# A change to a kernel

A Trainium2 kernel in raw Bass. Each change is traced through the code before it is run; then its result is given, and at the end why.

## The inputs

From the reference program:

~~~python
kernel_name = 'mk_lm_tower_d1_tok_ids512_r4_daef56'
~~~

The reference program's inputs, by name, type and shape:

~~~text
x: int32 [16, 256]
fside_BS_position: float32 [16, 256]
L0_tok_embeddings: float32 [3072, 128]
L0_tok_centers: float32 [3072]
L0_tok_log_variances: float32 [3072]
L0_attn_W_DQ: float32 [128, 64]
L0_attn_W_UQ: float32 [64, 256]
L0_attn_W_QR: float32 [64, 256]
L0_attn_W_DKV: float32 [128, 128]
L0_attn_W_UK: float32 [128, 64]
L0_attn_W_UV: float32 [128, 128]
L0_attn_W_KR: float32 [128, 64]
L0_attn_W_VR: float32 [128, 512]
L0_attn_W_O: float32 [512, 128]
L0_attn_q_ln_w: float32 [64]
L0_attn_kv_ln_w: float32 [128]
L0_attn_q_head_norm_w: float32 [64]
L0_attn_k_head_norm_w: float32 [64]
L0_ffn_w1: float32 [64, 128, 256]
L0_ffn_b1: float32 [64, 256]
L0_ffn_w2: float32 [64, 256, 128]
L0_ffn_b2: float32 [64, 128]
L0_ffn_router_w: float32 [128, 64]
L0_ffn_router_b: float32 [64]
~~~

## The kernel

This version passes the check below. Parts that the changes do not touch are left out, as marked.

~~~python
from contextlib import ExitStack
from dataclasses import dataclass
import numpy as np
import concourse.bass as bass
from concourse import mybir
F32 = mybir.dt.float32
F32R = mybir.dt.float32r
I32 = mybir.dt.int32
ACT = mybir.ActivationFunctionType
ALU = mybir.AluOpType
AX = mybir.AxisListType
P = 128
BATCH, SEQ, DIM = 16, 256, 128
TOKENS = BATCH * SEQ
# ... lines 15 to 19 left out
HEADS, KV, HD, DN, DR = 8, 2, 64, 32, 32
GROUP = HEADS // KV
# ... lines 22 to 50 left out
NH = HEADS + KV
LOW_AT, MIDDLE_AT, HIGH_AT = 34816, 53760, 135680
def after(eng, sem, value):
    if not isinstance(value, int) or value > 0:
        eng.wait_ge(sem, value)
def hold(eng, sem, value):
    eng.wait_ge(sem, value)
    if not isinstance(value, int):
# ... lines 59 to 78 left out
def in_range(t, n):
    return not isinstance(t, int) or 0 <= t < n
def lm_tower(nc, tok, pos, emb, centers, logvar, w_dq, w_uq, w_qr, w_dkv, w_uk, w_uv, w_kr, w_vr, w_o,
# ... lines 82 to 85 left out
    with ExitStack() as whole:
        scattered = whole.enter_context(nc.semaphore("scattered"))
        rows_back = [whole.enter_context(nc.semaphore(f"rows_back{q}")) for q in range(TILES // QUAD)]
        def keep(name, shape, dt=F32):
            return whole.enter_context(nc.sbuf_tensor(name, shape, dt))
# ... lines 91 to 96 left out
        with ExitStack() as attention:
            def part(name, shape, dt=F32):
                return attention.enter_context(nc.sbuf_tensor(name, shape, dt))
            w = {
                "latent": part("w_latent", [P, C_COLS]),
                "q": part("w_q", [P, GROUP, KV, HD]),
                "kv": part("w_kv", [P, KV * DN + KV * HD]),
                "out": part("w_out", [P, GROUP, DIM]),
                "q_in": part("wq_in", [P, GROUP, KV, HD]),
                "kv_in": part("wkv_in", [P, KV * DN + KV * HD]),
                "vr_in": part("vr_in", [P, GROUP, KV, HD]),
# ... lines 108 to 111 left out
                "cos": part("cos2", [P, SEQ // P, DR]),
                "sin": part("sin2", [P, SEQ // P, DR]),
            }
            causal = part("causal", [P, P])
# ... lines 116 to 121 left out
            with ExitStack() as tower:
# ... lines 123 to 128 left out
                spent, flag_of = embed_by_block(nc, tok, pos, centers, logvar, emb, e, ident, ones, ones_row, causal,
# ... lines 130 to 132 left out
            with ExitStack() as mid:
                qk = mid.enter_context(nc.sbuf_tensor("qk", [P, TILES, NH, HD], F32))
                v_all = mid.enter_context(nc.sbuf_tensor("v_all", [P, TILES, KV * HD], F32))
                rms = mid.enter_context(nc.sbuf_tensor("rms", [P, TILES, NH], F32))
                qkn = mid.enter_context(nc.sbuf_tensor("qkn", [P, 2, NH, HD], F32))
                v_s = mid.enter_context(nc.sbuf_tensor("v_s", [P, 2, 2, KV * HD], F32))
                q_t = mid.enter_context(nc.sbuf_tensor("q_t", [P, 2, GROUP, P], F32))
                k_t = mid.enter_context(nc.sbuf_tensor("k_t", [P, 2, SEQ], F32))
                neg_max = mid.enter_context(nc.sbuf_tensor("neg_max", [P, 4, HEADS], F32))
                rowsum = mid.enter_context(nc.sbuf_tensor("rowsum", [P, 4, HEADS], F32))
                rinv = mid.enter_context(nc.sbuf_tensor("rinv", [P, 4, HEADS], F32))
# ... lines 144 to 164 left out
                router, qk_normed, y_ready, mv_copied = attend(
                    nc, block, mid, h, ident, causal, w["out"], w["k_scale"], qk, v_all, rms, rms_ready, res_added,
                    tile_copied, qkn, v_s, q_t, k_t, neg_max, rowsum, rinv, mv, make_router, *last_heads)
# ... lines 168 to 170 left out
def load_attention(sp, w, loaded, w_dq, w_uq, w_qr, w_dkv, w_uk, w_uv, w_kr, w_vr, w_o, q_ln, kv_ln, q_hn, k_hn,
# ... lines 172 to 182 left out
    for lat in (slice(0, LQ), slice(LQ, 2 * LQ)):
        load(w["qln"][lat, :], q_ln.rearrange("(p a) -> p a", a=1))
    load(w["kvln"][:], kv_ln.rearrange("(p a) -> p a", a=1))
    for g in range(KV):
        heads_of = slice(g * GROUP, (g + 1) * GROUP)
        cols = slice(heads_of.start * DN, heads_of.stop * DN)
        wide = slice(heads_of.start * HD, heads_of.stop * HD)
        rows = slice(g * HD, (g + 1) * HD)
        load(w["vr_in"][:, :, g, :], w_vr[:, wide].rearrange("k (j d) -> k j d", d=HD))
        load(w["out"][rows, :, :], w_o[wide, :].rearrange("(j d) n -> d j n", d=HD))
        for lat in (slice(0, LQ), slice(LQ, 2 * LQ)):
            load(w["q_in"][lat, :, g, 0:DN], w_uq[:, cols].rearrange("k (j n) -> k j n", n=DN))
            load(w["q_in"][lat, :, g, DN:HD], w_qr[:, cols].rearrange("k (j n) -> k j n", n=DR))
        load(w["hn"][rows, 0:1], q_hn.rearrange("(p a) -> p a", a=1))
        load(w["hn"][rows, 1:2], k_hn.rearrange("(p a) -> p a", a=1))
    for c in range(2):
        at = slice(c * half, (c + 1) * half)
# ... lines 200 to 202 left out
def embed_buffers(nc, ctx):
    def sb(name, shape):
        return ctx.enter_context(nc.sbuf_tensor(name, shape, F32))
# ... lines 206 to 210 left out
def embed_by_block(nc, tok, pos, centers, logvar, emb, e, ident, ones, ones_row, causal, npos, wsum, rsum, source, flag,
# ... lines 212 to 215 left out
    with ExitStack() as ctx:
        def sb(name, shape, dt=F32):
            return ctx.enter_context(nc.sbuf_tensor("b_" + name, shape, dt))
        def sem(name):
            handle = ctx.enter_context(nc.semaphore("b_" + name))
            numbers.append(handle.num)
            return handle
# ... lines 223 to 234 left out
        earlier = sb("earlier", [P, P])
# ... lines 236 to 261 left out
        ps_g = ctx.enter_context(nc.psum_tensor("b_ps_g", [P, 4, 512], F32))
        ps_a = ctx.enter_context(nc.psum_tensor("b_ps_a", [P, 512], F32))
        ps_b = ctx.enter_context(nc.psum_tensor("b_ps_b", [P, 512], F32))
# ... lines 265 to 301 left out
        block = ctx.enter_context(nc.Block(name="by_block"))
        edges_at = slice(BLOCKS, BLOCKS + 3 * BLOCKS)
# ... lines 304 to 306 left out
        def _(sp):
            sp.dma_start(tok_rows[:], tok.rearrange("b (t p) -> (b t) p", p=P)).then_inc(rows_in, 16)
            sp.dma_start(pos_rows[:], pos.rearrange("b (t p) -> (b t) p", p=P)).then_inc(rows_in, 16)
            sp.dma_start(tok_all[:], tok.rearrange("(a b) s -> a (b s)", a=1).broadcast_to([BLOCKS, TOKENS])
# ... lines 311 to 314 left out
            sp.dma_start(by_slot[0:SPILL, :].rearrange("(s p) d -> p s d", p=P),
                         zeros[:].unsqueeze(1).broadcast_to([P, SLOT_TILES, P])).then_inc(cleared, 16)
            sp.dma_start(table[:], emb.rearrange("(c p) d -> p c d", p=P)).then_inc(table_in, 16)
            load_weights(sp)
            for to, row in ((e["cent"], centers), (e["neg_prec"], logvar)):
                sp.dma_start(to[:], row.rearrange("(a n) -> a n", a=1).broadcast_to([P, CENTERS])
                             ).then_inc(wide_in, 16)
            sp.wait_ge(scattered, 16 * TILES)
            for i in range(LOADS):
                at = slice(i * QUAD * P, (i + 1) * QUAD * P)
                sp.dma_start(gauss_s[:, i * QUAD:(i + 1) * QUAD, :],
                             by_slot[at, :].rearrange("(s p) d -> p s d", p=P)).then_inc(slots_in[i], 16)
            for i in range(LOADS):
                at = slice(i * QUAD * P, (i + 1) * QUAD * P)
# ... lines 329 to 333 left out
        def _(pool):
# ... lines 335 to 348 left out
            pool.affine_select(out=goes_on[:], in_=ones[:, 0:1].unsqueeze(2).broadcast_to([P, BLOCKS, TILES]),
# ... lines 350 to 352 left out
            pool.affine_select(out=causal[:], in_=zeros[:], compare_op=ALU.is_ge, fill=MASKED, base=0,
# ... lines 354 to 390 left out
        def _(dve):
            mark, settle, link = chain(dve, step_done, 0)
            def over_blocks(of_tiles):
                return of_tiles.unsqueeze(1).broadcast_to([P, BLOCKS, TILES])
            def over_tiles(of_blocks):
                return of_blocks.unsqueeze(2).broadcast_to([P, BLOCKS, TILES])
            def find_block(quads):
                for q in quads:
                    at = slice(q * QUAD * P, (q + 1) * QUAD * P)
# ... lines 400 to 403 left out
            dve.scalar_tensor_tensor(out=abs_rows[:], in0=tok_f[:], scalar=CHR_JUMP, in1=pos_rows[:],
                                     op0=ALU.mult, op1=ALU.add).then_inc(abs_ready, 1)
# ... lines 406 to 419 left out
            dve.tensor_reduce(counts[:], own[:], AX.X, ALU.add).then_inc(counted, 1)
            dve.wait_ge(masks, 3)
            link(dve.tensor_tensor_scan(rank[:].rearrange("p b t -> p (b t)"),
                                        goes_on[:].rearrange("p b t -> p (b t)"),
                                        own[:].rearrange("p b t -> p (b t)"), 0.0, ALU.mult, ALU.add))
            find_block(range(QUADS // 2, QUADS))
            dve.wait_ge(based, 1)
            link(dve.tensor_tensor(rank[:], rank[:], over_tiles(ps_b[:, 0:BLOCKS]), ALU.add))
            link(dve.tensor_tensor(rank[:], rank[:], own[:], ALU.mult))
            link(dve.tensor_reduce(place[:], rank[:].rearrange("p b t -> p t b"), AX.X, ALU.add))
            dve.tensor_scalar(known[:], place[:], 1.0, None, ALU.is_ge)
            link(dve.scalar_tensor_tensor(out=slot[:], in0=tokpos[:, 0, :], scalar=float(SLOTS), in1=place[:],
                                          op0=ALU.mult, op1=ALU.add))
            dve.scalar_tensor_tensor(out=held[:], in0=place[:], scalar=float(SLOTS), in1=known[:], op0=ALU.is_le,
                                     op1=ALU.mult)
            link(dve.scalar_tensor_tensor(out=slot[:], in0=slot[:], scalar=-1.0, in1=spill[:], op0=ALU.add,
                                          op1=ALU.subtract))
            link(dve.tensor_tensor(slot[:], slot[:], held[:], ALU.mult))
            link(dve.tensor_tensor(slot[:], slot[:], spill[:], ALU.add))
# ... lines 439 to 470 left out
            dve.tensor_tensor(edge_diag[:], ident[0:BLOCKS, 0:BLOCKS].unsqueeze(1).broadcast_to([BLOCKS, 3, BLOCKS]),
                              edges[:].unsqueeze(2).broadcast_to([BLOCKS, 3, BLOCKS]), ALU.mult
# ... lines 473 to 481 left out
            link(dve.scalar_tensor_tensor(out=far[:], in0=own[:], scalar=MASKED, in1=far[:], op0=ALU.mult, op1=ALU.add))
# ... lines 483 to 551 left out
def embed_general(nc, e, h, ident, npos, wsum_out, rsum_out, source, mixed_rows, stored, flag_of, spent):
# ... lines 553 to 555 left out
    with ExitStack() as ctx:
        def sb(name, shape, dt=F32):
            return ctx.enter_context(nc.sbuf_tensor("g_" + name, shape, dt))
        def sem(name):
            return ctx.enter_context(nc.semaphore("g_" + name))
# ... lines 561 to 567 left out
        ps_t = [ctx.enter_context(nc.psum_tensor(f"g_ps_t{k}", [P, PC, P], F32)) for k in range(PARTS)]
        ps_h = ctx.enter_context(nc.psum_tensor("g_ps_h", [P, 2, 512], F32))
# ... lines 570 to 582 left out
        block = ctx.enter_context(nc.Block(name="g_embed"))
# ... lines 584 to 629 left out
        def _(dve):
# ... lines 631 to 642 left out
            def step(t, r):
# ... lines 644 to 652 left out
                if not isinstance(t, int) or t >= 3:
# ... lines 654 to 690 left out
def front(nc, block, signals, h, ident, ones, w, w_loaded, wsum, rsum, source, mixed_rows, stored, rows_back, qk, v_all,
# ... lines 692 to 697 left out
    K_NOPE, V_AT = slice(0, KV * DN), slice(KV * DN, KV * (DN + HD))
    W_RES = slice(C_KR, C_COLS)
    RES_COLS = C_COLS - C_KR
    KR_AT, RES_AT = slice(0, KV * DR), slice(KV * DR, RES_COLS)
    KV_COLS = KV * (DN + HD)
    SS_KV, SS_Q = 2 * P, 2 * P + QUAD
    with ExitStack() as ctx:
        def sb(name, shape, dt=F32):
            return ctx.enter_context(nc.sbuf_tensor("p_" + name, shape, dt))
        def sem(name):
            return signals.enter_context(nc.semaphore("p_" + name))
        vr_t = sb("vr_t", [P, GROUP, DIM])
# ... lines 710 to 730 left out
        sq = sb("sq", [P, 4, NH, HD])
        hs = sb("hs", [P, 2, QUAD, NH])
        h_root = sb("h_root", [P, QUAD, NH])
        ps_xkv = ctx.enter_context(nc.psum_tensor("p_ps_xkv", [P, 512], F32))
        ps_cqs = ctx.enter_context(nc.psum_tensor("p_ps_cqs", [P, 512], F32))
        ps_rkv = ctx.enter_context(nc.psum_tensor("p_ps_rkv", [P, SLOTS_OF, 512], F32))
        ps_q = ctx.enter_context(nc.psum_tensor("p_ps_q", [P, SLOTS_OF, 512], F32))
# ... lines 738 to 762 left out
        def both(n):
            first = tile_of(n)
            return slice(first, first + 3, 2)
        def both_in_quad(n):
            return slice(ORDER[n % QUAD], ORDER[n % QUAD] + 3, 2)
# ... lines 768 to 776 left out
        def sum_up(dve, n):
            if in_range(n, TILES):
                dve.wait_ge(squared, n + 2)
                dve.tensor_reduce(hs[:, n // QUAD % 2, both_in_quad(n), :], sq[:, n % 4:n % 4 + 2], AX.X, ALU.add
                                  ).then_inc(head_sums, 2)
        def head_means(dve, q):
            if in_range(q, QUADS):
                b = q % 2
                dve.wait_ge(head_sums, (q + 1) * QUAD)
                dve.scalar_tensor_tensor(out=hs[:, b, :, 0:HEADS], in0=hs[:, b, :, 0:HEADS], scalar=1.0 / HD,
                                         in1=eps_q[:, b].unsqueeze(2).broadcast_to([P, QUAD, HEADS]),
                                         op0=ALU.mult, op1=ALU.add)
                dve.tensor_scalar(hs[:, b, :, HEADS:NH], hs[:, b, :, HEADS:NH], 1.0 / HD, RMS_EPS, ALU.mult,
                                  ALU.add).then_inc(hs_ready, 1)
# ... lines 791 to 805 left out
        def _(act):
# ... lines 807 to 834 left out
            def copy_tile(n):
                if in_range(n, TILES):
# ... lines 837 to 841 left out
                    act.activation(qk[:, t, 0:HEADS, :], ps_q[:, b, :].rearrange("p (n d) -> p n d", d=HD), ACT.Copy)
                    act.wait_ge(kv_ready, n // QUAD + 1)
                    act.wait_ge(res_added, n + 1)
                    act.activation(qk[:, t, HEADS:NH, 0:DN], k_nope, ACT.Copy, scale=rms_of)
                    act.activation(qk[:, t, HEADS:NH, DN:HD], k_rope, ACT.Copy)
# ... lines 847 to 869 left out
        def _(dve):
            mark, settle, link = chain(dve, dve_step, 0)
            def statistics(q):
                if in_range(q, QUADS):
                    b, at = q % 2, slice(q * QUAD, (q + 1) * QUAD)
# ... lines 875 to 881 left out
                    dve.tensor_tensor(var_eps[:, b], mean_var[:, b, :, 1], eps_w[:, at], ALU.add
# ... lines 883 to 890 left out
            def latent_means(q):
                if in_range(q, QUADS):
                    after(dve, hs_ready, q - 1)
                    dve.wait_ge(ss_ready, q + 1)
                    dve.tensor_scalar(eps_q[:, q % 2], ps_cqs[:, SS_Q:SS_Q + QUAD], RMS_EPS / LQ, RMS_EPS * RMS_EPS,
                                      ALU.mult, ALU.add)
                    dve.tensor_scalar(kv_mean[:], ps_cqs[:, SS_KV:SS_KV + QUAD], 1.0 / LKV, RMS_EPS, ALU.mult, ALU.add
# ... lines 898 to 902 left out
            def residual(n):
                if in_range(n, TILES):
                    t = tile_of(n)
                    dve.wait_ge(products, n + 1)
                    dve.scalar_tensor_tensor(out=h[:, t, :], in0=h[:, t, :], scalar=rsum[:, t:t + 1],
                                             in1=ps_rkv[:, n % SLOTS_OF, RES_AT], op0=ALU.mult, op1=ALU.add
                                             ).then_inc(res_added, 1)
            def rotate(n):
                if in_range(n, TILES):
                    parity = tile_of(n) % 2
                    pair = qk[:, both(n)]
                    cos = w["cos"][:, parity:parity + 1, :].unsqueeze(1).broadcast_to([P, 2, NH, DR])
                    sin = w["sin"][:, parity:parity + 1, :].unsqueeze(1).broadcast_to([P, 2, NH, DR])
                    after(dve, roped, n)
                    dve.wait_ge(tile_copied, n + 2)
                    dve.tensor_tensor(turned_sin[:, :, :, 0:half], pair[:, :, :, DN + half:HD], sin[:, :, :, 0:half],
                                      ALU.mult)
                    dve.tensor_tensor(turned_sin[:, :, :, half:DR], pair[:, :, :, DN:DN + half], sin[:, :, :, half:DR],
                                      ALU.mult)
                    link(dve.tensor_tensor(turned_cos[:], pair[:, :, :, DN:HD], cos, ALU.mult))
                    dve.tensor_tensor(pair[:, :, :, DN:HD], turned_cos[:], turned_sin[:], ALU.add).then_inc(roped, 2)
# ... lines 924 to 931 left out
            dve.scalar_tensor_tensor(out=w["k_scale"][:], in0=w["hn"][:, 0:1], scalar=float(HD) ** -0.5,
# ... lines 933 to 963 left out
        def _(pe):
            pe.wait_ge(w_loaded, 16 * LOADS_OF_ATTENTION)
            for j in range(GROUP):
                last = pe.transpose(ps_q[:, 0, j * P:(j + 1) * P], w["vr_in"][:, j].rearrange("k g d -> k (g d)"),
                                    ident[:])
            last.then_inc(vr_turned, 1)
            pe.wait_ge(vr_copied, 1)
            for j in range(GROUP):
                last = pe.matmul(ps_rkv[:, 0, 0:DIM], vr_t[:, j, :], w["out"][:, j, :], start=(j == 0),
                                 stop=(j == GROUP - 1))
            last.then_inc(m_ready, 1)
            def turn_x(q):
                if in_range(q, QUADS):
                    pe.wait_ge(x_normed, q + 1)
                    after(pe, c_copied, q)
                    for k in range(QUAD):
                        last = pe.transpose(ps_xkv[:, k * P:(k + 1) * P], xn[:, k, :], ident[:])
                    last.then_inc(x_turned, 1)
            def latents(q):
                if in_range(q, QUADS):
                    pe.wait_ge(x_copied, q + 1)
                    after(pe, kv_mean_ready, q)
                    for g in range(2):
                        pe.matmul(ps_cqs[g * LQ:(g + 1) * LQ, 0:2 * P], w["latent"][:, C_Q:C_KV],
                                  x_t[:, q % 2, g * 2 * P:(g + 1) * 2 * P], start=True, stop=True)
                    pe.matmul(ps_xkv[:], w["latent"][:, C_KV:C_KR], x_t[:, q % 2], start=True, stop=True
                              ).then_inc(c_ready, 1)
            def sums(q):
                if in_range(q, QUADS):
                    pe.wait_ge(c_copied, q + 1)
                    for k in range(QUAD):
                        pe.matmul(ps_cqs[:, SS_KV + k:SS_KV + k + 1], ckv_sq[:, k * P:(k + 1) * P], ones[:, 0:1], start=True, stop=True)
                    for k in range(2):
                        last = pe.matmul(ps_cqs[:, SS_Q + k:SS_Q + k + 3:2], cq_sq[:, k * P:(k + 1) * P], halves[:],
                                         start=True, stop=True)
                    last.then_inc(ss_ready, 1)
            def pair(n):
                if in_range(n, TILES):
                    b = n // QUAD % 2
                    if n == 0:
                        pe.wait_ge(w_ready, 1)
                    pe.wait_ge(c_copied, n // QUAD + 1)
                    after(pe, tile_copied, n + 2 - SLOTS_OF)
                    for m in range(2):
                        k = ORDER[(n + m) % QUAD]
                        rows = slice(m * LQ, (m + 1) * LQ)
                        pe.matmul(ps_q[:, (n + m) % SLOTS_OF, :], cq_t[rows, b, k % 2 * P:(k % 2 + 1) * P],
                                  w["q"][rows].rearrange("k j g d -> k (j g d)"), start=True, stop=True)
                    for m in range(2):
                        k, slot = ORDER[(n + m) % QUAD], (n + m) % SLOTS_OF
                        at = slice(k * P, (k + 1) * P)
                        pe.matmul(ps_rkv[:, slot, 0:RES_COLS], x_t[:, b, at], w["latent"][:, W_RES], start=True,
                                  stop=True)
                        pe.matmul(ps_rkv[:, slot, RES_COLS:RES_COLS + KV_COLS], ckv_t[:, b, at], w["kv"][:],
                                  start=True, stop=True).then_inc(products, 1)
            turn_x(0)
            for s in range(QUADS + 1):
                first = (s - 1) * QUAD
                pair(first)
                latents(s)
                pair(first + 2)
                sums(s)
                turn_x(s + 1)
        def last_head_sums(dve):
            sum_up(dve, TILES - 2)
            head_means(dve, QUADS - 1)
        def last_head_roots(act):
            root_heads(act, QUADS - 1)
        def last_head_rms(dve):
            head_rms(dve, QUADS - 1)
        return last_head_sums, last_head_roots, last_head_rms
def attend(nc, block, signals, h, ident, causal, w_out, k_scale, qk, v_all, rms, rms_ready, res_added, tile_copied, qkn, v_s, q_t,
           k_t, neg_max, rowsum, rinv, mv, make_router, last_head_sums, last_head_roots, last_head_rms):
    UNITS = 2 * BATCH
    FIRST_EXPS = 5
    with ExitStack() as ctx:
        def sb(name, shape, dt=F32):
            return ctx.enter_context(nc.sbuf_tensor(name, shape, dt))
        def sem(name):
            return signals.enter_context(nc.semaphore(name))
        sm = sb("sm", [P, 4, HEADS, SEQ])
        p_t = sb("p_t", [P, 2, HEADS, P])
        o_t = sb("o_t", [P, GROUP, P])
        stats = sb("a_stats", [P, 6])
        mv_ring = sb("a_mv_ring", [P, 4, 2])
        ps_qy = ctx.enter_context(nc.psum_tensor("ps_qy", [P, GROUP, P], F32))
        ps_ko = ctx.enter_context(nc.psum_tensor("ps_ko", [P, GROUP, P], F32))
        ps_s = ctx.enter_context(nc.psum_tensor("ps_s", [P, HEADS, SEQ], F32))
        ps_p = ctx.enter_context(nc.psum_tensor("ps_p", [P, HEADS, P], F32))
        banks_s = [ps_s[:, 2 * k:2 * k + 2, :].rearrange("p n k -> p (n k)") for k in range(4)]
        banks_p = [ps_p[:, 4 * k:4 * k + 4, :].rearrange("p n k -> p (n k)") for k in range(2)]
        router = make_router(banks_s[0:2], banks_s[2:4], banks_p)
        qk_normed = sem("qk_normed")
        q_turned = sem("q_turned")
        k_turned = sem("k_turned")
# ... lines 1059 to 1064 stand in the diff
        rinv_ready = sem("rinv_ready")
        p_normed = sem("p_normed")
        v_ready = sem("v_ready")
        p_turned = sem("p_turned")
        p_copied = sem("p_copied")
        mixed = sem("mixed")
        o_copied = sem("o_copied")
        y_ready = sem("y_ready")
        y_added = sem("y_added")
        stats_ready = sem("stats_ready")
        mv_ready = sem("mv_ready")
        mv_copied = sem("mv_copied")
# ... lines 1077 to 1082 stand in the diff
            with eng.Fori(2, (UNITS - 4) // 4) as i:
                for r in range(4):
                    step(i * 4 + r, r)
            for u in range(UNITS - 4, UNITS + 5):
                step(u, u % 4)
        @block.scalar
        def _(act):
            def copy_k(u, r):
                if in_range(u, UNITS):
                    q, s = r % 2, r // 2 % 2
                    act.wait_ge(k_turned, u + 1)
                    act.activation(k_t[:, s, q * P:(q + 1) * P], ps_ko[:, 0, :], ACT.Copy, scale=k_scale[:, 0:1]
                                   ).then_inc(k_copied, 1)
            def copy_p(u, r, k):
                if in_range(u, UNITS):
                    act.wait_ge(p_turned, blocks_before(u, r) + k + 1)
                    act.activation(p_t[:, k], ps_p[:], ACT.Copy).then_inc(p_copied, 1)
            def exps(u, r, heads_of):
                if in_range(u, UNITS):
                    keys = (r % 2 + 1) * P
                    if 0 in heads_of:
                        act.wait_ge(max_ready, u + 1)
                    for n in heads_of:
                        last = act.activation(sm[:, r, n, 0:keys], sm[:, r, n, 0:keys], ACT.Exp,
                                              bias=neg_max[:, r, n:n + 1], accum_out=rowsum[:, r, n:n + 1])
                    if HEADS - 1 in heads_of:
                        last.then_inc(exp_done, 1)
            def copy_mv(u):
                if in_range(u, UNITS):
                    act.wait_ge(mv_ready, u + 4)
                    act.activation(mv[:, bass.ds(u, 4), :], mv_ring[:], ACT.Copy).then_inc(mv_copied, 1)
            def step(u, r):
                if r == 1:
                    copy_mv(u - 9)
                if isinstance(u, int) and u == UNITS + 3:
                    router.first_exps(act, 0)
                copy_p(u - 4, r, 0)
                copy_k(u + 1, (r + 1) % 4)
                exps(u - 2, (r - 2) % 4, range(FIRST_EXPS, HEADS))
                if isinstance(u, int) and u == UNITS + 3:
                    router.copy_x(act, 1)
                if r % 2:
                    copy_p(u - 4, r, 1)
                exps(u - 1, (r - 1) % 4, range(0, FIRST_EXPS))
                if isinstance(u, int) and u == 0:
                    last_head_roots(act)
                if isinstance(u, int) and u == UNITS + 1:
                    router.root(act, 0)
                    router.norm(act, 0)
                    router.warm_exp(act)
                if isinstance(u, int) and u == UNITS + 2:
                    router.copy_x(act, 0)
                    router.norm(act, 1)
                if isinstance(u, int) and u == UNITS + 3:
                    router.second_exps(act, 0)
                    router.norm(act, 2)
            copy_k(0, 0)
            all_steps(act, step)
            router.first_exps(act, 1)
            router.copy_x(act, 2)
            router.second_exps(act, 1)
            router.first_exps(act, 2)
            router.copy_x(act, 3)
            copy_mv(UNITS - 4)
        @block.gpsimd
        def _(pool):
            def norm_qk(u, r):
                if in_range(u, UNITS):
                    after(pool, q_turned, u - 1)
                    pool.tensor_tensor(qkn[:, r % 2], qk[:, u], rms[:, bass.ds(u, 1), :]
                                       .rearrange("p a n -> p (a n)").unsqueeze(2).broadcast_to([P, NH, HD]),
                                       ALU.mult).then_inc(qk_normed, 1)
            def copy_v(u, r):
                if in_range(u, UNITS):
                    q, s = r % 2, r // 2 % 2
                    after(pool, mixed, u - 2 - q)
                    pool.tensor_copy(v_s[:, s, q, :], v_all[:, u, :]).then_inc(v_ready, 1)
            def norm_p(u, r):
                if in_range(u, UNITS):
                    keys = (r % 2 + 1) * P
                    pool.wait_ge(rinv_ready, u + 1)
                    pool.tensor_tensor(sm[:, r, :, 0:keys], sm[:, r, :, 0:keys],
                                       rinv[:, r, :].unsqueeze(2).broadcast_to([P, HEADS, keys]), ALU.mult
                                       ).then_inc(p_normed, 1)
            def step(u, r):
                norm_p(u - 3, (r - 3) % 4)
                copy_v(u - 3, (r - 3) % 4)
                norm_qk(u + 2, (r + 2) % 4)
            pool.wait_ge(rms_ready, 1)
            norm_qk(0, 0)
            norm_qk(1, 1)
            all_steps(pool, step)
        @block.vector
        def _(dve):
            def copy_q(u, r):
                if in_range(u, UNITS):
                    dve.wait_ge(q_turned, u + 1)
                    dve.tensor_copy(q_t[:, r % 2], ps_qy[:]).then_inc(q_copied, 1)
            def copy_o(u):
                if in_range(u, UNITS):
                    dve.wait_ge(mixed, u + 1)
                    dve.tensor_copy(o_t[:], ps_ko[:]).then_inc(o_copied, 1)
            def add_y(u):
                if in_range(u, UNITS):
                    dve.wait_ge(y_ready, u + 1)
# ... lines 1188 to 1204 stand in the diff
                    dve.tensor_reduce(neg_max[:, r, :], sm[:, r, :, 0:(r % 2 + 1) * P], AX.X, ALU.max, negate=True
                                      ).then_inc(max_ready, 1)
            def invert(u, r):
                if in_range(u, UNITS):
                    dve.wait_ge(exp_done, u + 1)
                    dve.reciprocal(rinv[:, r, :], rowsum[:, r, :]).then_inc(rinv_ready, 1)
            def statistics(u, slot):
                if in_range(u, UNITS):
                    hold(dve, y_added, u + 1)
                    if not isinstance(u, int) or u > 0:
                        hold(dve, mv_ready, u)
                    dve.bn_stats(stats[:], h[:, u, :]).then_inc(stats_ready, 1)
                    if slot == 0:
                        after(dve, mv_copied, u // 4)
                    hold(dve, stats_ready, u + 1)
                    dve.bn_aggr(mv_ring[:, slot, :], stats[:]).then_inc(mv_ready, 1)
            def step(u, r):
                copy_o(u - 5)
                if isinstance(u, int) and u == UNITS + 3:
                    router.maximum(dve, 0)
                    router.probabilities(dve, 0)
                    router.choose(dve, 0)
                    router.maximum(dve, 1)
                if isinstance(u, int) and u == UNITS + 4:
                    router.probabilities(dve, 1)
# ... lines 1230 to 1239 stand in the diff
                if isinstance(u, int) and u == 1:
                    last_head_rms(dve)
                if isinstance(u, int) and u == UNITS + 1:
                    dve.wait_ge(mv_copied, UNITS // 4 - 1)
                    router.shifted_of(dve, 0)
                    router.deviations(dve, 0)
            all_steps(dve, step)
        @block.tensor
        def _(pe):
            def project_out(u):
                if in_range(u, UNITS):
                    pe.wait_ge(o_copied, u + 1)
                    for j in range(GROUP):
                        last = pe.matmul(ps_qy[:, 0, :], o_t[:, j, :], w_out[:, j, :], start=(j == 0),
                                         stop=(j == GROUP - 1))
                    last.then_inc(y_ready, 1)
            def turn_p(u, r, k):
                if in_range(u, UNITS):
                    if k == 0:
                        pe.wait_ge(p_normed, u + 1)
                    after(pe, p_copied, blocks_before(u, r) + k)
                    for n in range(HEADS):
                        last = pe.transpose(ps_p[:, n, :], sm[:, r, n, k * P:(k + 1) * P], ident[:])
                    last.then_inc(p_turned, 1)
            def turn_q(u, r):
                if in_range(u, UNITS):
                    after(pe, y_added, u - 5)
                    after(pe, q_copied, u)
                    for j in range(GROUP):
                        last = pe.transpose(ps_qy[:, j, :], qkn[:, r % 2, KV * j:KV * (j + 1), :]
                                            .rearrange("p n d -> p (n d)"), ident[:])
                    last.then_inc(q_turned, 1)
            def turn_k(u, r):
                if in_range(u, UNITS):
                    pe.wait_ge(qk_normed, u + 1)
                    after(pe, o_copied, u - 5)
                    after(pe, k_copied, u)
                    pe.transpose(ps_ko[:, 0, :], qkn[:, r % 2, HEADS:NH, :].rearrange("p n d -> p (n d)"), ident[:]
                                 ).then_inc(k_turned, 1)
            def mix(u, r):
                if in_range(u, UNITS):
                    q, s = r % 2, r // 2 % 2
                    if in_range(u + 5, UNITS):
                        pe.wait_ge(k_copied, u + 6)
# ... lines 1284 to 1291 stand in the diff
                                             p_t[:, k, g * GROUP:(g + 1) * GROUP, :].rearrange("p j q -> p (j q)"),
                                             start=(k == 0), stop=(k == q))
                    last.then_inc(mixed, 1)
            def score(u, r):
                if in_range(u, UNITS):
                    q, s = r % 2, r // 2 % 2
# ... lines 1298 to 1308 stand in the diff
                    router.turn_x(pe, 2)
                turn_p(v, r, 0)
                if isinstance(u, int) and u == UNITS + 3:
                    router.turn_x(pe, 1)
                turn_k(u + 1, (r + 1) % 4)
                score(u, r)
                if r % 2:
                    turn_p(v, r, 1)
                project_out(u - 5)
                if isinstance(u, int) and u == UNITS + 2:
                    pe.wait_ge(masked, UNITS)
                    router.turn_x(pe, 0)
                if isinstance(u, int) and u == UNITS + 3:
                    router.logit(pe, 1)
                mix(v, r)
                if isinstance(u, int) and u == UNITS + 2:
                    router.logit(pe, 0)
                turn_q(u + 1, (r + 1) % 4)
            turn_k(0, 0)
            turn_q(0, 0)
            pe.wait_ge(res_added, TILES)
            pe.wait_ge(tile_copied, TILES)
            all_steps(pe, step)
        return router, qk_normed, y_ready, mv_copied
class Place:
    def __init__(self, nc, at):
        self.nc, self.at = nc, at
    def __call__(self, name, shape, dt=F32):
        size = 4
        for n in shape[1:]:
            size = size * n
        handle = self.nc.alloc_sbuf_tensor_at(name, shape, dt, offset=self.at)
        self.at = self.at + (size + 31) // 32 * 32
        return handle
@dataclass
class Routing:
    load_router: object
    root: object
    norm: object
    norm_late: object
    warm_exp: object
    copy_x: object
    first_exps: object
    second_exps: object
    weigh: object
    copy_comb: object
    low_x: object
    shifted_of: object
    deviations: object
    maximum: object
    probabilities: object
    choose: object
    choose_round: object
    choose_end: object
    copy_b1: object
    turn_x: object
    logit: object
    turn_b1: object
    turn_comb: object
    hi_ready: object
    x_used: object
    exp_one: object
    b1_copied: object
    comb_copied: object
def routing(nc, signals, sb, lasting, ps_x, ps_l, ps_c, h, ident, ones_row, router_rev, router_b_rev, mv, rstd, x_hi,
            x_lo, comb_t, y_sum, f, b_t):
    QT = GT // P
    QUADS = TILES // QT
    HC = HIDDEN // P
    PART_TILES = (slice(0, TILES - QT), slice(TILES - QT, TILES))
    def sem(name):
        return signals.enter_context(nc.semaphore(name))
    rw = sb("rw", [P, EXPERTS])
    rb = sb("rb", [1, EXPERTS])
    shifted = sb("r_shifted", [P, TILES])
    root_of = sb("r_root", [P, TILES])
    shift = sb("r_shift", [P, TILES])
    warm = sb("r_warm", [P, 1])
    xn = sb("r_xn", [P, 2, QT, DIM])
    x_s = sb("x_s", [P, 2, GT])
# ... lines 1389 to 1426 left out
    def cols(q):
        return slice(q * GT, (q + 1) * GT)
    def kept(early, group, q):
        if q < EARLY:
            return early[:, q % 2]
        at = slice((q - EARLY) % 2 * half_group, ((q - EARLY) % 2 + 1) * half_group)
# ... lines 1433 to 1437 left out
    def spread(of_tile):
        return of_tile.unsqueeze(2).broadcast_to([P, QT, EXPERTS])
# ... lines 1440 to 1454 left out
    def norm_late(pool, q):
        pool.wait_ge(ln_ready, 2 if q == QUADS - 1 else 1)
        pool.wait_ge(turned, q - 1)
        for k in range(QT):
            t = q * QT + k
            last = pool.tensor_scalar(xn[:, q % 2, k, :], h[:, t, :], rstd[:, t:t + 1], shift[:, t:t + 1], ALU.mult,
                                      ALU.add)
# ... lines 1462 to 1503 left out
    def shifted_of(dve, part):
        at = PART_TILES[part]
        dve.tensor_scalar(shifted[:, at], mv[:, at, 1], LN_EPS, None, ALU.add).then_inc(var_eps, 1)
    def deviations(dve, part):
        at = PART_TILES[part]
# ... lines 1509 to 1519 left out
    def probabilities(dve, q):
        if in_range(q, QUADS):
# ... lines 1522 to 1525 left out
            dve.scalar_tensor_tensor(out=neg_s1[:], in0=s1[:, b], scalar=-2.0, in1=s1[:, b], op0=ALU.mult,
                                     op1=ALU.add).then_inc(p_step, 1)
# ... lines 1528 to 1533 left out
        before = q * (2 * len(ROUNDS_OF_CHOICE) + 2)
# ... lines 1535 to 1549 left out
    def choose_end(dve, q):
        b, rounds = q % 2, len(ROUNDS_OF_CHOICE)
        before = q * (2 * rounds + 2)
# ... lines 1553 to 1557 left out
        dve.tensor_reduce(s2[:], top[:, b], AX.X, ALU.add).then_inc(top_step, 1)
# ... lines 1559 to 1578 left out
    def logit(pe, q):
        if in_range(q, QUADS):
# ... lines 1581 to 1583 left out
            pe.matmul(ps_l[b][:, 0:QT * EXPERTS], ones_row[:],
                      rb[:].unsqueeze(1).broadcast_to([1, QT, EXPERTS]), start=True, stop=False)
# ... lines 1586 to 1596 left out
        last = pe.transpose(ps_c[1][:, HC * EXPERTS:(HC + 1) * EXPERTS], f["b2_rows"][:], ident[0:EXPERTS, 0:EXPERTS])
# ... lines 1598 to 1705 left out
def expert_buffers(nc, ctx, low, high):
    def sem(name):
        return ctx.enter_context(nc.semaphore(name))
# ... lines 1709 to 1725 left out
class ExpertLoads:
# ... lines 1727 to 1736 left out
    def write_rows(self, sp, router, q):
        at = slice(q * GT, (q + 1) * GT)
        sp.wait_ge(router.comb_copied, q + 1)
        sp.dma_start(self.comb_rows[:, at], self.comb_t[:, at]).then_inc(self.f["rows_out"], 16)
    def first_row(self, sp, e, g):
        at = slice(g * GT, (g + 1) * GT)
        row = self.comb_rows[EXPERTS - 1 - e:EXPERTS - e, at]
        sp.dma_start(self.f["c_row"][:, e, at], row.broadcast_to([P, GT])).then_inc(self.f["first_in"][g], 16)
    def row(self, sp, w, e, r):
        row = self.comb_rows[bass.ds(EXPERTS - 1 - e, 1), bass.ds(w * SWEEP_TOKENS, SWEEP_TOKENS)]
        sp.dma_start(self.f["c_row"][:, r, :], row.broadcast_to([P, SWEEP_TOKENS])).then_inc(self.f["row_in"][r], 16)
# ... lines 1748 to 1754 left out
def experts(nc, block, signals, middle, high, h, ident, x_hi, x_lo, f, loader, b_t, gelu_out, weighed, y_sum, router,
# ... lines 1756 to 1767 left out
    with ExitStack() as ctx:
        def sem(name):
            return signals.enter_context(nc.semaphore(name))
# ... lines 1771 to 1774 left out
        ps_h = ctx.enter_context(nc.psum_tensor("f_ps_h", [P, 2, HC, GT], F32))
        ps_y = ctx.enter_context(nc.psum_tensor("f_ps_y", [P, YS, GT], F32))
        ps_t = ctx.enter_context(nc.psum_tensor("f_ps_t", [P, 2, GT], F32))
# ... lines 1778 to 1791 left out
        def quad_of(i):
            return EARLY + (i - 3) // 2 if isinstance(i, int) and i % 2 and 3 <= i < WOVEN else None
# ... lines 1794 to 1805 left out
        def _(sp):
# ... lines 1807 to 1811 left out
            def store(w):
                for g in range(GROUPS):
                    sp.wait_ge(y_added, w * GROUPS + g + 1)
                    tiles = slice(g * GTILES, (g + 1) * GTILES)
# ... lines 1816 to 1834 left out
        def _(pool):
            def add(w, s, r):
                g = r % GROUPS
                pool.wait_ge(weigh_done, w * STEPS + s + 1)
                if not isinstance(s, int) or s >= 2 * GROUPS:
                    pool.wait_ge(added, w * ADDS + s - 2 * GROUPS + 1)
                pool.tensor_tensor(y_sum[:, w, g, :], y_sum[:, w, g, :], weighed[:, r % 2, :], ALU.add
# ... lines 1842 to 1845 left out
            def step(w, i, r):
                if r % GROUPS == 2:
                    rest(w * EXPERTS + i * WRING + r // GROUPS + 3, (r // GROUPS + 3) % WRING)
                add(w, i * BODY + r, r)
# ... lines 1850 to 1862 left out
        def _(act):
            def gelu(S, e, r):
                if not isinstance(S, int) or S >= GELUS:
# ... lines 1866 to 1871 left out
            def high(S, r):
                if not isinstance(S, int) or S >= 0:
                    act.wait_ge(gelu_done, S + 1)
                    if not isinstance(S, int) or S >= RING:
                        act.wait_ge(summed, S - (RING - 1))
                    act.activation(g_hi[:, r % RING], gelu_out[:, r % GELUS], ACT.Copy).then_inc(hi_ready, 1)
            def round_ahead(E, r, loaded):
                if in_range(E, SWEEPS * EXPERTS):
                    act.wait_ge(f["w_in"][r], loaded)
                    if not isinstance(E, int) or E >= WRING:
# ... lines 1882 to 1903 left out
        def _(dve):
            def weigh(w, i, r):
                s, g, k = i * BODY + r, r % GROUPS, r // GROUPS
                S = w * STEPS + s
                if w == 0 and isinstance(i, int) and i == 0:
# ... lines 1909 to 1912 left out
                if isinstance(s, int) and s < GROUPS:
                    to = y_sum[:, w, g, :]
                else:
                    to = weighed[:, r % 2, :]
                    if not isinstance(s, int) or s >= GROUPS + 2:
# ... lines 1918 to 1921 left out
                dve.scalar_tensor_tensor(out=to, in0=ps_y[:, r % YS, :],
                                         scalar=b_t[:, HC, bass.ds(i * WRING + k, 1)],
                                         in1=c_row[:, k, g * GT:(g + 1) * GT], op0=ALU.add, op1=ALU.mult
                                         ).then_inc(weigh_done, 1)
            def low(S, r):
                if not isinstance(S, int) or 0 <= S < SWEEPS * STEPS:
# ... lines 1928 to 1930 left out
            def add_y(w, g):
                dve.wait_ge(y_turned, w * GROUPS + (g + 1))
                tiles = slice(w * (GROUPS * GTILES) + g * GTILES, w * (GROUPS * GTILES) + (g + 1) * GTILES)
                dve.tensor_tensor(h[:, tiles, :], h[:, tiles, :], ps_t[:, g % 2, :].rearrange("p (t d) -> p t d", d=DIM),
                                  ALU.add).then_inc(y_added, 1)
            def step(w, i, r):
                weigh(w, i, r)
                low(w * STEPS + i * BODY + r + 2, (r + 2) % BODY)
                if w == 0 and isinstance(i, int) and 1 <= i < WOVEN - 1 and r % GROUPS == 1:
# ... lines 1940 to 1947 left out
            for w in range(SWEEPS):
                for r in range(BODY):
                    step(w, 0, r)
                    if w and r < GROUPS:
                        add_y(w - 1, r)
                bodies(dve, w, lambda i, r: step(w, i, r))
            for g in range(GROUPS):
                add_y(SWEEPS - 1, g)
        @block.tensor
        def _(pe):
            def tokens(w, g):
                return slice(w * SWEEP_TOKENS + g * GT, w * SWEEP_TOKENS + (g + 1) * GT)
            def first(S, e, w, r, reuse):
# ... lines 1961 to 1965 left out
                for c in range(HC):
                    at = slice(c * P, (c + 1) * P)
# ... lines 1968 to 1972 left out
            def second(S, r, reuse):
# ... lines 1974 to 1977 left out
                for c in range(HC):
                    at = slice(c * P, (c + 1) * P)
# ... lines 1980 to 1983 left out
            def pair(w, i, r):
# ... lines 1985 to 2000 left out
            for w in range(SWEEPS):
# ... lines 2002 to 2008 left out
                if w == 0:
                    for i in range(1, WOVEN):
                        for r in range(BODY):
                            pair(w, i, r)
                            if quad_of(i) and r == 6:
                                router.turn_comb(pe, quad_of(i))
                with pe.Fori(1 if w else WOVEN, BODIES) as i:
                    for r in range(BODY):
                        pair(w, i, r)
# ... lines 2018 to 2021 left out
_OUTS = [((BATCH, SEQ, DIM), "float32")]
def kernel(**inputs):
# ... lines 2024 to 2027 left out
    freqs = np.outer(np.arange(SEQ, dtype=np.float32), inv_freq)
# ... lines 2029 to 2057 left out
~~~

## The check

Each version is built for the chip and then run in the instruction-level simulator with its race detector on. The run must end, and the outputs must be finite and agree with the reference within bounds. A version can fail by a data race, a semaphore race, a deadlock, NaN or inf, wrong values, a read of memory that it has not written, or a refusal by the build. The simulator fills memory that was never written with NaN and refuses most reads of bytes that still belong to an earlier tile.

## Change 1, to the kernel above

~~~diff
--- before.py
+++ after.py
@@ -1059,6 +1059,7 @@
         q_copied = sem("q_copied")
         k_copied = sem("k_copied")
         scored = sem("scored")
+        far_scored = sem("far_scored")
         masked = sem("masked")
         max_ready = sem("max_ready")
         exp_done = sem("exp_done")
@@ -1077,6 +1078,8 @@
         def blocks_before(u, r):
             whole = u // 2 if isinstance(u, int) else (u - r % 2) // 2
             return whole * 3 + r % 2
+        def pairs_before(u):
+            return u // 2 if isinstance(u, int) else (u - 1) // 2
         def all_steps(eng, step):
             for u in range(8):
                 step(u, u % 4)
@@ -1188,17 +1191,18 @@
                     dve.tensor_tensor(h[:, u, :], h[:, u, :], ps_qy[:, 0, :], ALU.add).then_inc(y_added, 1)
             def copy_far(u, r):
                 if in_range(u, UNITS) and r % 2:
-                    dve.wait_ge(scored, u + 1)
-                    dve.tensor_copy(sm[:, r, :, 0:P], ps_s[:, :, 0:P])
+                    dve.wait_ge(far_scored, pairs_before(u) + 1)
+                    dve.tensor_copy(sm[:, r, :, 0:P], ps_s[:, :, 0:P]).then_inc(masked, 1)
             def mask(u, r):
                 if in_range(u, UNITS):
                     q = r % 2
                     dve.wait_ge(scored, u + 1)
                     if q:
                         after(dve, p_turned, blocks_before(u - 4, r) + q + 1)
-                    dve.tensor_tensor(sm[:, r, :, q * P:(q + 1) * P], ps_s[:, :, q * P:(q + 1) * P],
-                                      causal[:].unsqueeze(1).broadcast_to([P, HEADS, P]), ALU.add
-                                      ).then_inc(masked, 1)
+                    last = dve.tensor_tensor(sm[:, r, :, q * P:(q + 1) * P], ps_s[:, :, q * P:(q + 1) * P],
+                                             causal[:].unsqueeze(1).broadcast_to([P, HEADS, P]), ALU.add)
+                    if not q:
+                        last.then_inc(masked, 1)
             def maximum(u, r):
                 if in_range(u, UNITS):
                     dve.wait_ge(masked, u + 1)
@@ -1230,10 +1234,10 @@
                     router.choose(dve, 1)
                 copy_q(u, r)
                 maximum(u - 1, (r - 1) % 4)
+                mask(u, r)
                 copy_far(u, r)
-                mask(u, r)
+                add_y(u - 5)
                 invert(u - 2, (r - 2) % 4)
-                add_y(u - 5)
                 statistics(u - 5, (r - 5) % 4)
                 if isinstance(u, int) and u == 0:
                     last_head_sums(dve)
@@ -1284,8 +1288,8 @@
                     else:
                         pe.wait_ge(o_copied, u)
                     pe.wait_ge(v_ready, u + 1)
-                    pe.wait_ge(p_copied, blocks_before(u, r) + q + 1)
                     for k in range(q + 1):
+                        pe.wait_ge(p_copied, blocks_before(u, r) + k + 1)
                         for g in range(KV):
                             at = slice(g * HD, (g + 1) * HD)
                             last = pe.matmul(ps_ko[at, :, :].rearrange("p j q -> p (j q)"), v_s[:, s, k, at],
@@ -1298,11 +1302,12 @@
                     pe.wait_ge(q_copied, u + 1)
                     pe.wait_ge(k_copied, u + 1)
                     after(pe, masked, u)
-                    for n in (n for pair in range(GROUP) for n in (pair, pair + GROUP)):
-                        at = slice(n // GROUP * HD, (n // GROUP + 1) * HD)
-                        last = pe.matmul(ps_s[:, n, 0:(q + 1) * P], q_t[at, q, n % GROUP, :],
-                                         k_t[at, s, 0:(q + 1) * P], start=True, stop=True)
-                    last.then_inc(scored, 1)
+                    for k, ready in ((q, scored), (0, far_scored))[:q + 1]:
+                        for n in (n for pair in range(GROUP) for n in (pair, pair + GROUP)):
+                            at = slice(n // GROUP * HD, (n // GROUP + 1) * HD)
+                            last = pe.matmul(ps_s[:, n, k * P:(k + 1) * P], q_t[at, q, n % GROUP, :],
+                                             k_t[at, s, k * P:(k + 1) * P], start=True, stop=True)
+                        last.then_inc(ready, 1)
             def step(u, r):
                 v = u - 4
                 if isinstance(u, int) and u == UNITS + 4:
~~~

### Trace

1. The hunks, in order.
- A semaphore `far_scored` is added.
- `pairs_before(u)` is added, giving u // 2 for an integer and (u - 1) // 2 for a register value.
- `copy_far` waits on `far_scored` instead of `scored` and now increments `masked`. `mask` increments `masked` only for even units. Both read `ps_s` and write `sm`.
- DVE step order becomes `mask`, `copy_far`, `add_y`, `invert`, where it was `copy_far`, `mask`, `invert`, `add_y`.
- `mix` waits on `p_copied` once per k instead of once for all.
- `score` splits an odd unit into two groups of eight matmuls: columns P:2P with `scored`, then columns 0:P with `far_scored`.

2. Counts of the new semaphore. PE increments `far_scored` only when q = 1, so units 1, 3, 5 bring it to 1, 2, 3. `copy_far(1)` waits for 0 + 1 = 1, `copy_far(3)` for 2, and `copy_far(31)` for 15 + 1 = 16. In the Fori, `step(i * 4 + r, r)` calls `copy_far` with odd r only, so (4i + r - 1) // 2 is exact: i = 2, r = 1 gives 4, so the wait is 5, and units 1, 3, 5, 7, 9 have made five increments. The counts agree. `scored` still rises once per unit through `[:q + 1]`, whose first entry is `(q, scored)`.

3. Counts of `masked`. An even unit increments in `mask` through `if not q`. An odd unit increments in `copy_far`, under `r % 2`. That is one per unit, 32 in all, as `maximum` (u + 1), `score` (u) and `pe.wait_ge(masked, UNITS)` need. For odd units the increment sits on the later of two DVE instructions. The Trainium skill's ScalarE/VectorE queue is strict FIFO, and a next DVE op that is not held may start early, but completion of the later copy follows 1024 further elements behind the mask. `maximum` also waits for that copy's semaphore. Nothing here fails on the printed lines.

4. Is `sm` overwritten too early? `mask` of odd u writes `sm[:, r, :, P:2P]`, last read by `turn_p(u - 4, r, 1)`. Its `after(dve, p_turned, blocks_before(u - 4, r) + q + 1)` names that second transpose group: for u = 5, blocks_before(1) = 1 and the wait is 3. `copy_far` writes columns 0:P, read by `turn_p(u - 4, r, 0)`, which PE issues before `score(u)`. MATMULs complete in program order by the skill's TensorE page, so `far_scored` covers it. This closes.

5. What does PE do while `mask` reads `ps_s`? `ps_s` is [P, 8, 256] fp32, 8 KiB per partition, four banks of 2 KiB. Each bank holds two heads with both column halves: for head 0, columns 0:128 are bytes 0 to 511 and columns 128:256 are bytes 512 to 1023 of one bank. The near and far halves of a head therefore always share a bank. All outputs are `ps_s[:, n, ...]`, so all four quadrants are written; `at` only selects contraction rows.

6. Unit 1 by hand. PE waits for `q_copied` 2, `k_copied` 2, `masked` 1, then runs k = 1: eight matmuls into columns 128:256, the last one incrementing `scored` to 2. With no wait between, k = 0 follows: eight matmuls into columns 0:128 of the same four banks. DVE at step 1 runs `copy_q(1)`, `maximum(0)`, then `mask(1)`: `dve.wait_ge(scored, 2)` is met after the first group. Its other wait is blocks_before(-3, 1) + 2 = -2 * 3 + 1 + 2 = -3, and `after` emits nothing for an integer of 0 or less. So the mask reads `ps_s[:, :, P:2P]` in all four banks while PE may be writing the far columns.

7. Does a later unit escape? For u = 3, blocks_before(-1, 3) + 2 = -3 + 1 + 2 = 0, again no wait. For u = 5 the wait is `p_turned` ≥ 3, and the third increment comes from `turn_p(1, 1, 1)`, which PE issues after both groups of `score(5)`. In-order completion then puts the far matmuls before the mask. So units 5, 7, up to 31 are ordered by accident of the `sm` wait, and units 1 and 3 are not.

8. Is the overlap in units 1 and 3 closed by some other wait? `copy_far`'s `far_scored` wait used to be placed, as `scored`, before `mask`; now it comes after it in DVE order. `score` itself has only its three waits, all before the first group. In time, `maximum(0)` on DVE covers 1024 elements, and PE can run the near group meanwhile. After `scored`, eight far matmuls remain and the mask streams 1024 elements. The bytes are disjoint. The skill's PSUM page, however, makes a TensorE write and a VectorE read in one bank and quadrant a `PSUM_COLLISION` even at disjoint columns, and asks for guarding by bank. Nothing orders this pair.

9. The `start=True` of the far group clears bits over the whole bank, including the near columns. Data stays, and every near matmul is a finished single-instruction group, so no sum is lost.

10. `mix`: for k = 0 the wait is blocks_before + 1, for k = 1 it is blocks_before + 2. `copy_p(u, r, k)` makes exactly those increments after writing `p_t[:, k]`. The matmuls start on `ps_ko` after `o_copied` or `k_copied`, so its bank has no reader in the gap. Overwriting `p_t[:, 0]` for the next unit needs `turn_p` issued after this `mix`. This closes.

11. `add_y` before `invert`: `add_y(u - 5)` needs `project_out(u - 5)`, which follows `score(u)` and `turn_p(u - 4)`. Those need `masked` u, `p_normed` u - 3 and `copy_p(u - 4, 0)`. ACT reaches that copy after `exps(u - 2, first part)`, which needs `maximum(u - 2)` from DVE step u - 1. None needs `invert(u - 2)`, so there is no cycle. `mask` for odd u waiting on `turn_p(u - 4, r, 1)` is also reachable, as PE does not need `mask(u)` before it.

12. Ranking. The semaphore counts, `mix` and the DVE reordering hold. The fault met first is at unit 1, repeated at unit 3: DVE's masked read of the near halves runs unordered against PE's far matmuls in the same four banks. The forecast is a PSUM bank conflict reported as a data race.

Verdict before the run: it fails with a data race (chance of passing: 12 in 100).

### Result

The version failed with a data race.

~~~text
PsumBankConflict: PSUM bank conflict (core 0): DVE READ(ps_s) and the earlier PE WRITE(ps_s) both use PSUM bank 2, partitions 0-31, and nothing orders them: the earlier instruction is PE instruction #371 and engine DVE is only synchronized with PE instructions through #368.
Prior Instruction I-4317 :  PE Matmult out=[dt.float32@ps_s_set+256:[[2048, 128], [1, 128]]] in=[dt.float32@k_t_set:[[512, 64], [1, 128]], dt.float32@q_t_set+640:[[1024, 64], [1, 128]]] start_tensor_calc=True stop_tensor_calc=True tile_size=(64, 128) tile_position=(0, 0) 
Current Instruction I-3785 : DVE TensorTensor wait:S[scored]>=2 out=[dt.float32@sm_set+2176:[[8192, 128], [256, 8], [1, 128]]] in=[dt.float32@ps_s_set+128:[[2048, 128], [256, 8], [1, 128]], dt.float32@causal_set:[[128, 128], [0, 8], [1, 128]]] op=AluOpType.add 
~~~

## Trying a fix

Step 6 found this: PE's write at `ps_s`+256 is head 1's far block, DVE's read from +128 under `scored` >= 2 is `mask(1)`, both touching bank 2. Near and far blocks need separate banks; only waiting for `far_scored` would lose the overlap that the split provides.

~~~diff
--- before.py
+++ after.py
@@ -1049,7 +1049,7 @@
         ps_qy = ctx.enter_context(nc.psum_tensor("ps_qy", [P, GROUP, P], F32))
         ps_ko = ctx.enter_context(nc.psum_tensor("ps_ko", [P, GROUP, P], F32))
-        ps_s = ctx.enter_context(nc.psum_tensor("ps_s", [P, HEADS, SEQ], F32))
+        ps_s = ctx.enter_context(nc.psum_tensor("ps_s", [P, 2, HEADS, P], F32))
         ps_p = ctx.enter_context(nc.psum_tensor("ps_p", [P, HEADS, P], F32))
-        banks_s = [ps_s[:, 2 * k:2 * k + 2, :].rearrange("p n k -> p (n k)") for k in range(4)]
+        banks_s = [ps_s[:, k // 2, k % 2 * 4:k % 2 * 4 + 4, :].rearrange("p n k -> p (n k)") for k in range(4)]
         banks_p = [ps_p[:, 4 * k:4 * k + 4, :].rearrange("p n k -> p (n k)") for k in range(2)]
         router = make_router(banks_s[0:2], banks_s[2:4], banks_p)
@@ -1193,5 +1193,5 @@
                 if in_range(u, UNITS) and r % 2:
                     dve.wait_ge(far_scored, pairs_before(u) + 1)
-                    dve.tensor_copy(sm[:, r, :, 0:P], ps_s[:, :, 0:P]).then_inc(masked, 1)
+                    dve.tensor_copy(sm[:, r, :, 0:P], ps_s[:, 0, :, :]).then_inc(masked, 1)
             def mask(u, r):
                 if in_range(u, UNITS):
@@ -1200,5 +1200,5 @@
                     if q:
                         after(dve, p_turned, blocks_before(u - 4, r) + q + 1)
-                    last = dve.tensor_tensor(sm[:, r, :, q * P:(q + 1) * P], ps_s[:, :, q * P:(q + 1) * P],
+                    last = dve.tensor_tensor(sm[:, r, :, q * P:(q + 1) * P], ps_s[:, q, :, :],
                                              causal[:].unsqueeze(1).broadcast_to([P, HEADS, P]), ALU.add)
                     if not q:
@@ -1306,5 +1306,5 @@
                         for n in (n for pair in range(GROUP) for n in (pair, pair + GROUP)):
                             at = slice(n // GROUP * HD, (n // GROUP + 1) * HD)
-                            last = pe.matmul(ps_s[:, n, k * P:(k + 1) * P], q_t[at, q, n % GROUP, :],
+                            last = pe.matmul(ps_s[:, k, n, :], q_t[at, q, n % GROUP, :],
                                              k_t[at, s, k * P:(k + 1) * P], start=True, stop=True)
                         last.then_inc(ready, 1)
~~~

The near block of an odd unit fills the last two banks of `ps_s` and the far block the first two, so `mask(1)` and `mask(3)` share no bank with PE. The total stays four banks, and `banks_s` names the same ones. Heads 0 to 3 and 4 to 7, on different row tiles, also use different banks. `masked` still guards reuse. Some risk remains in the changed order of work or a hidden second fault. Chance of passing: 88 in 100.

The patched version passed the check.

The run confirms that `ps_s` as `[P, 2, HEADS, P]` passes the simulator's check, with `banks_s`, `mask`, `copy_far` and `score` following the new layout; the patched version was not run on a chip. The patch cures the fault: the near and far blocks of an odd unit lie in separate banks. It adds no wait and gives up no part of the change. The printed code shows no other place to mend.

## Why change 1 failed

The deciding rule, from the message and the Trainium skill's PSUM page, is that two engines must be ordered per bank and quadrant, even at disjoint columns. Before the change `score` raised `scored` only after all columns, so that wait covered the whole bank. By that page a chip is harmed whenever the two overlap in time: an error notification and mostly wrong data for the reader. Not run on a chip.

The trace in hindsight. The forecast was right. Steps 5 and 6 decided it, and both hold. The message confirms unit 1; the same conflict in unit 3 follows from the counts in step 7 and was not shown by a run. Step 8's remarks on timing are an estimate, but the finding rests on missing order. The patched version keeps the counters, the `mix` waits and the DVE order and passes, which bears those parts out in the simulator.

To carry over. When one group of matmuls is split so that a Vector or Scalar reader can start after the first part, check that the later part writes no PSUM bank and quadrant being read, or that a wait orders the two, since disjoint columns of one bank still conflict; do this also for the first units, where `after` emits no wait.
